# A change to a kernel

A Trainium2 kernel in raw Bass. Each change is traced through the code before it is run; then its result is given, and at the end why.

## The inputs

From the reference program:

~~~python
kernel_name = 'mk_macaron_d1_jaxref_r4_378d84'
~~~

The reference program's inputs, by name, type and shape:

~~~text
L0_attn_x: float32 [4, 1024, 256]
L0_attn_log_dt: float32 [256]
L0_attn_log_A_real: float32 [256, 32]
L0_attn_A_imag: float32 [256, 32]
L0_attn_C_real: float32 [256, 32]
L0_attn_C_imag: float32 [256, 32]
L0_attn_W: float32 [256, 256]
L0_attn_b: float32 [256]
L0_ffn_w1_w: float32 [1024, 256]
L0_ffn_w1_s: float32 [1024]
L0_ffn_w2_w: float32 [1024, 256]
L0_ffn_w2_s: float32 [1024]
L0_ffn_h1_w: float32 [1024, 1024]
L0_ffn_h1_s: float32 [1024]
L0_ffn_h2_w: float32 [1024, 1024]
L0_ffn_h2_s: float32 [1024]
L0_ffn_w3_w: float32 [256, 1024]
L0_ffn_w3_s: float32 [256]
~~~

## The kernel

This version passes the check below. Parts that the changes do not touch are left out, as marked.

~~~python
# ... lines 1 to 3 stand in the diff
from concourse import mybir
P = 128
D = 256
HID = 1024
KH = HID // P
B = 4
L = 1024
NB = L // P
NT = B * NB
CH = 512
TPC = CH // P
NC = B * L // CH
PASSES = 2 * NC
# ... lines 17 to 21 left out
F16 = mybir.dt.float16
# ... lines 23 to 26 left out
E0, E1, E2 = 10, 7, 8
EQ = 12
EX, ED, EI, EY, EG, EW = 10, 12, 18, 0, 6, 10
EP, EK, EC = 12, 9, 12
# ... lines 31 to 83 left out
    rows = np.arange(P)[:, None] < 64
# ... lines 85 to 89 left out
H1, H2, REST = 0, 8, 16
MIXED = [("u", 0), ("u", 1), ("u", 2), ("u", 3), ("d", 0), ("u", 4), ("u", 5), ("d", 1), ("u", 6), ("u", 7)]
UPS = [REST + n for n, (what, _) in enumerate(MIXED) if what == "u"]
DOWNS = [REST + n for n, (what, _) in enumerate(MIXED) if what == "d"]
MIXED_GATES = [sum(what == "u" for what, _ in MIXED[:n + 1]) - 1 for n in range(len(MIXED))]
USES = [(what, m, l) for what, m in MIXED for l in range(2 if what == "u" else 1)]
# ... lines 96 to 99 left out
POOL_CASTS = (1, 3, 5, 7, 9)
ACT_CASTS = (0, 2, 4, 6, 8, 10)
def T(i, s):
    return KH + SLOTS * i + s
# ... lines 104 to 109 left out
FIRST = 5
# ... lines 111 to 129 left out
ROUNDS = (range(0, 3), range(3, 4))
RC = 16
FACTORS_HIGH_AT, FACTORS_LOW_AT = T(1, 20), T(1, 23)
# ... lines 133 to 139 stand in the diff
        self.slot = slot
class Strand:
    def __init__(self, steps):
        self.steps, self.at, self.owed, self.over = steps, 0, 0.0, False
    def run(self, slot, time=None):
# ... lines 145 to 156 left out
    def wait_ge(self, sem, n):
        if n > self.seen.get(id(sem), 0):
            self.seen[id(sem)] = n
            self.e.wait_ge(sem, n)
class Chain:
    def __init__(self, e, w, sem):
        self.e, self.w, self.sem, self.n = e, w, sem, 0
# ... lines 164 to 167 left out
    def after(self, n=None):
# ... lines 169 to 178 left out
    def two(self, o, a, f, g, op0, op1):
        self.after()
        return self.done(self.e.tensor_scalar(o, a, f, g, op0, op1))
# ... lines 182 to 210 left out
def build_program(nc, x, w12, wh, w3, sc, s3, bias, wt, ks, cst, cst16, out):
    with ExitStack() as ctx:
        def sb(name, shape, dt=F32):
            return ctx.enter_context(nc.sbuf_tensor(name, shape, dt))
        def sem(name):
            return ctx.enter_context(nc.semaphore(name))
        wall = sb("wall", [P, 22528], F16)
        W12 = wall[:, 0:4096].rearrange("p (h l k n) -> p h l k n", h=2, l=2, k=2)
        WH = wall[:, 4096:20480].rearrange("p (l q k n) -> p l q k n", l=2, q=4, k=KH)
        W3 = wall[:, 20480:22528].rearrange("p (k n) -> p k n", k=KH)
        hab = sb("hab", [P, 2, KH, 2, CH], F16)
        h0 = sb("h0", [P, 2, 2, CH], F16)
        xr = sb("xr", [P, NT, D])
        xnp = sb("xnp", [P, TPC, D])
        sil = sb("sil", [P, 2, CH])
        ht = sb("ht", [P, 3, CH])
        g3 = sb("g3", [P, 3, NB, D])
        arena = sb("arena", [P, 10880])
# ... lines 229 to 234 left out
        scf = sb("scf", [P, 4, KH])
# ... lines 236 to 239 left out
        half = sb("half", [P, TPC])
        bad = sb("bad", [P, 12])
        los = sb("los", [P, N_SPLITS])
        one = sb("one", [P, 1])
        one2 = sb("one2", [P, 1])
# ... lines 245 to 250 stand in the diff
        dft16 = cs[:, C_DA:C_WC].bitcast(F16)
        inv16 = dft16[:, 6 * P:8 * P].rearrange("p (q h n) -> p q h n", q=2, h=2)
        win16 = cs[:, C_WC:C_END].bitcast(F16).rearrange("p (h n) -> p h n", h=2)
        w16 = wts[:, :, :].rearrange("p k n -> p (k n)").bitcast(F16).rearrange("p (h k n) -> p h k n", h=2, k=2)
# ... lines 255 to 269 left out
        s_ = [small[:, 448 + 64 * i:512 + 64 * i] for i in range(9)]
# ... lines 271 to 290 left out
        y16 = [pair16(arena[:, 6144 + 1024 * i:6144 + 1024 * (i + 1)]) for i in range(2)]
        yl_flat, yr_flat = arena[:, 4096:5120], arena[:, 5120:6144]
        yodd = arena[:, 5120:5632]
# ... lines 294 to 299 stand in the diff
        pieces += [(wh[:, 2048 * i:2048 * (i + 1)], wall[:, 4096 + 2048 * i:4096 + 2048 * (i + 1)]) for i in range(8)]
        pieces += [(w3, wall[:, 20480:22528])]
        def stage_of(i):
            k = i % STAGES
            return kt.rearrange("p j d -> p (j d)") if k == 3 else stage[:, 2048 * k:2048 * (k + 1)]
        s_x = [sem(f"s_x{i}") for i in range(NC)]
        s_x0a, s_cst, s_scl, s_ks, s_s3, s_bb, s_wt, s_dft = (sem(f"s_{n}") for n in (
            "x0a", "cst", "scl", "ks", "s3", "bb", "wt", "dft"))
        s_w0 = [sem(f"s_w0{i}") for i in range(2)]
        s_st = [sem(f"s_st{i}") for i in range(STAGES)]
        s_again = [sem(f"s_again{i}") for i in range(2)]
        s_out = [sem(f"s_out{i}") for i in range(NC)]
        s_cast, s_castp, s_cast2, s_same = sem("s_cast"), sem("s_castp"), sem("s_cast2"), sem("s_same")
        s_square, s_cube = sem("s_square"), sem("s_cube")
        s_up, s_hid, s_down = sem("s_up"), sem("s_hid"), sem("s_down")
        s_silu, s_gate, s_gelu, s_hi, s_lo = (sem(f"s_{n}") for n in ("silu", "gate", "gelu", "hi", "lo"))
        s_y, s_xup, s_sc, s_init = sem("s_y"), sem("s_xup"), sem("s_sc"), sem("s_init")
        s_ln, s_lnc, s_rs, s_rsc = sem("s_ln"), sem("s_lnc"), sem("s_rs"), sem("s_rsc")
        s_halved = sem("s_halved")
        s_nrm, s_phi, s_plo, s_t0 = sem("s_nrm"), sem("s_phi"), sem("s_plo"), sem("s_t0")
        s_tr = sem("s_tr")
        s_dve, s_pool = sem("s_dve"), sem("s_pool")
        s_ed, s_sin, s_half = sem("s_ed"), sem("s_sin"), sem("s_half")
        s_xn, s_xhi, s_yhi, s_ghi = sem("s_xn"), sem("s_xhi"), sem("s_yhi"), sem("s_ghi")
        s_pm, s_rnd, s_kt = ([sem(f"s_{n}{e}") for e in range(2)] for n in ("pm", "rnd", "kt"))
        s_spec, s_gd, s_xd, s_xf, s_inv, s_cg, s_proj = (sem(f"s_{n}") for n in (
# ... lines 326 to 331 stand in the diff
            return 3 * KH * i + KH * l + m
        def bank_use(i, what, n=0):
            if what == "up":
                return 34 * i - 2 + USES.index(("u", n // 2, n % 2)) if i else n
            if what == "hid":
                return 16 + 34 * i + n
            return 34 * i + 32 + (USES.index(("d", n, 0)) if i + 1 < PASSES else n)
        def bank_free(n):
            if n < 16:
                return (s_gate if n % 2 else s_silu), n // 2 + 1
            i, s = divmod(n - 16, 34)
            if s < 16:
                return s_lo, tile(i, 1, s) + 1
            what, m, l = USES[s - 16] if i + 1 < PASSES else ("d", s - 16, 0)
            if what == "u":
                return (s_gate if l else s_silu), KH * (i + 1) + m + 1
            return s_xup, 2 * i + m + 1
        def source(p):
            i, s = divmod(p, 3 * KH)
            return ht[:, (KH * i + s) % 3, :] if s < KH else psf[bank_use(i, "hid", s - KH) % MAIN][:, :]
# ... lines 352 to 357 stand in the diff
            return 16 * (i // STAGES + (i % STAGES > 0))
        def cast_of(p):
            return (s_castp, POOL_CASTS.index(p) + 1) if p in POOL_CASTS else (s_cast, ACT_CASTS.index(p) + 1)
        mark, pmark = {}, {}
# ... lines 362 to 477 left out
        def dve_program(e):
# ... lines 479 to 484 left out
            def split_low(p):
                l, m = p // KH % 3, p % KH
                w.wait_ge(s_hi, p + 1)
                e.scalar_tensor_tensor(
                    out=hab[:, buffer(p), m, 1, :], in0=source(p), scalar=2.0 ** E2 if l else 1.0,
                    in1=hab[:, buffer(p), m, 0, :], op0=ALU.mult, op1=ALU.subtract,
                    accum_out=los[:, p:p + 1]).then_inc(s_lo, 1)
            def gate(i, m):
                p = tile(i, 0, m)
# ... lines 494 to 509 stand in the diff
                w.wait_ge(s_y, at + 1)
                if i < NC:
                    w.wait_ge(s_x[i], 16)
                else:
                    w.wait_ge(s_dve, mark["x2", (i - NC) // 2][1])
                e.tensor_tensor(rows, rows, v, ALU.add).then_inc(s_xup, 1)
            def sums(i):
                c, rows = i % NC, rows_of(i)
                for t in range(TPC):
# ... lines 519 to 522 left out
                    else:
                        w.wait_ge(s_dve, mark["x2", c // 2][1])
# ... lines 525 to 701 left out
            def bias_rows(b):
                rows = xr[:, NB * b:NB * (b + 1), :]
# ... lines 704 to 722 left out
            def fixed(i, s):
                time, t = 0, now["slot"]
# ... lines 725 to 728 left out
                if t == KH - 1:
                    w.wait_ge(s_s3, 16)
                    e.tensor_scalar(s3b[:, :], s3b[:, :], 0.5 * 2.0 ** -E2, None, ALU.mult).then_inc(s_sc, 1)
                if t == PROJECTION_AT + 2:
# ... lines 733 to 735 left out
                    time += 700
                if t == TAPS_LOW_AT:
                    time += taps_low()
# ... lines 739 to 744 stand in the diff
                        time += conv_sums((u + 2) // 2, part)
                if 0 <= u + 1 < 2 * B:
                    if s == XFOLD_AT:
# ... lines 748 to 766 left out
                if 0 <= i < PASSES - 1:
                    at_sums, _, at_low = norm_slots(i)
# ... lines 769 to 774 left out
            def slot(i, s):
                now["slot"] = T(i, s)
                quota = (0 if s < 0 else TAPS_BESIDE[s] if i < FIRST - 1 else BESIDE[s]) - fixed(i, s)
                strand.run(now["slot"], quota)
            e.memset(one[:, :], 1.0).then_inc(s_init, 1)
            e.memset(hab[:, 1, 0, 0, :], 0.0).then_inc(s_init, 1)
# ... lines 781 to 783 left out
            for n, e2 in enumerate((-E0, E1 - E0, -E1, -E2)):
                e.tensor_scalar(scf[:, n, :], scr[:, n, :], 2.0 ** e2, None, ALU.mult).then_inc(s_sc, 1)
# ... lines 786 to 788 left out
            for m in range(KH):
                gate(0, m)
                if m:
                    split_low(tile(0, 0, m - 1))
                if m + 1 == KH:
# ... lines 794 to 803 stand in the diff
                            gate(i + 1, m)
                        last = tile(i + 1, 0, MIXED_GATES[n]) - (what == "u" and m + 1 < KH)
                        while behind <= last:
                            split_low(behind)
                            behind += 1
                        if what == "d":
                            down(i, m)
# ... lines 811 to 817 stand in the diff
                    e.tensor_scalar(los[:, :], los[:, :], 1e30, None, ALU.is_lt).then_inc(s_fl, 1)
                    w.wait_ge(s_fl, 2)
                    e.reduce_sum(tot[:, 0:1], los[:, :], AXX).then_inc(s_fl, 1)
                    e.reduce_sum(tot[:, 1:2], bad[:, 0:WEIGHT_PIECES], AXX).then_inc(s_fl, 1)
                    w.wait_ge(s_fl, 4)
                    e.tensor_tensor(tot[:, 0:1], tot[:, 0:1], tot[:, 1:2], ALU.subtract).then_inc(s_fl, 1)
                    for g in range(len(groups(i))):
# ... lines 825 to 831 stand in the diff
            ch = Chain(e, w, s_pool)
            now = {"slot": 0}
            def scales_of(i):
# ... lines 835 to 841 left out
                e.tensor_tensor(r, r, half[:, :], ALU.pow).then_inc(s_rs, 1)
# ... lines 843 to 875 left out
            def first_products(u):
# ... lines 877 to 879 left out
                w.wait_ge(s_dve, mark["xlo", u][1])
                if u:
                    w.wait_ge(s_dve, mark["y", u - 1][1])
                    w.wait_ge(s_inv, 2 * u)
                ch.done(e.tensor_tensor(xf[:, 0], xf[:, 1], xf[:, 2], ALU.add))
                yield 2600
                ch.after()
                total = ch.done(e.tensor_tensor(
# ... lines 888 to 895 stand in the diff
                        tv, xf[:, 0, 0:NB - j], g3[:, 0, j, ds].unsqueeze(1).to_broadcast([P, NB - j, P]), ALU.mult))
                    yield 300 + 2.3 * P * (NB - j)
                    ch.after(k)
                    add = e.tensor_tensor(acc[:, 0, j:NB], acc[:, 0, j:NB], tv, ALU.add)
                    if j + 1 == NB:
                        add.then_inc(s_c0, 1)
# ... lines 902 to 932 left out
            for i in range(PASSES):
                for s in range(SLOTS):
                    now["slot"] = T(i, s)
                    if 0 < i < PASSES - 1 and s == norm_slots(i)[0]:
                        scales_of(i + 1)
                    b = (i - FIRST + 1) // 2
# ... lines 939 to 944 stand in the diff
            def cast_first():
                w.wait_ge(s_w0[0], 16)
                e.activation(W12[:, 0, 0, :, 0:D], first_w[:, 0, :, 0:D], ACT.Copy).then_inc(s_cast, 1)
            def cast(p):
                w.wait_ge(s_st[p % STAGES], st_count(p))
                e.activation(pieces[p][1], stage_of(p), ACT.Copy).then_inc(s_cast, 1)
            def silu(i, m):
                n = KH * i + m
# ... lines 953 to 960 stand in the diff
                if l:
                    w.wait_ge(s_gelu, 2 * KH * i + s - KH + 1)
                else:
                    w.wait_ge(s_gate, KH * i + m + 1)
                e.activation(hab[:, buffer(p), m, 0, :], source(p), ACT.Copy,
                             scale=2.0 ** E2 if l else 1.0).then_inc(s_hi, 1)
            def gelu(i, s):
                l, m = divmod(s, KH)
                bank = source(tile(i, 1, s))
                w.wait_ge(s_hid, 2 * KH * i + s + 1)
                e.activation(bank, bank, ACT.Gelu, scale=scf[:, 2 + l, m:m + 1]).then_inc(s_gelu, 1)
            def high_first(k):
                w.wait_ge(s_t0, k + 1)
                e.activation(h0[:, k, 0, :], pss[k][:, :], ACT.Copy, scale=2.0 ** E0).then_inc(s_phi, 1)
            def norm(i, k):
# ... lines 976 to 978 left out
                rows = xr[:, TPC * (i % NC):TPC * (i % NC + 1), :]
# ... lines 980 to 985 left out
            def tables():
# ... lines 987 to 993 left out
                for q in range(2):
                    e.activation(pb[:, 2 * q, :], pj[q].rearrange("p d h j -> p (d h j)"), ACT.Copy,
                                 scale=2.0 ** EP).then_inc(s_half, 1)
# ... lines 997 to 1077 left out
            def slot(i, s):
                t = T(i, s)
                for p, at in CAST_AT.items():
                    if t == at:
                        cast(p)
                if t == PROJECTION_AT:
                    w.wait_ge(s_wt, 16)
                    e.activation(w16[:, 0].rearrange("p k n -> p (k n)"), wt_raw, ACT.Copy,
                                 scale=2.0 ** EW).then_inc(s_half, 1)
                if s >= 0 and i + 1 < PASSES:
                    for k in range(2):
                        if s == norm_slots(i)[1][k]:
                            norm(i + 1, k)
                for strand in strands:
                    strand.run(t)
                if t == TAPS_HIGH_AT:
                    taps_high()
                if t + 2 in SAME_AT[P_WH:P_W3]:
                    square(SAME_AT.index(t + 2))
                if t in SPECTRUM_COPY_AT:
                    spectrum(SPECTRUM_COPY_AT.index(t))
                u = i - FIRST
                if 0 <= u + 1 < 2 * B:
                    for part in range(2):
                        if s == XN_AT[part]:
                            x_normed(u + 1, part)
                    if s == XHIGH_AT:
                        x_high(u + 1)
                    for n in range(4):
                        if s == XOUT_AT[n]:
                            x_out(u + 1, n)
                if 0 <= u < 2 * B:
                    if s == YHIGH_AT:
                        y_high(u)
                    for half in range(2):
                        if s == YODD_AT[half]:
                            y_odd(u, half)
                        if s == GELU_AT[half]:
                            gelu_high(u, half)
# ... lines 1117 to 1122 left out
            for m in range(KH):
                silu(0, m)
                if m:
                    split_high(tile(0, 0, m - 1))
                if m + 1 == KH:
# ... lines 1128 to 1138 stand in the diff
                            silu(i + 1, m)
                        last = tile(i + 1, 0, MIXED_GATES[n]) - (what == "u" and m + 1 < KH)
                        while behind <= last:
                            split_high(behind)
# ... lines 1143 to 1145 left out
        def pe_program(e):
            w = Waits(e)
            side_free = [None] * 3
            def main(n):
                if n >= MAIN:
                    w.wait_ge(*bank_free(n - MAIN))
                return psf[n % MAIN]
            def side(k, sem, count):
                if side_free[k]:
                    w.wait_ge(*side_free[k])
                side_free[k] = sem, count
                return pss[k]
            def first_rows():
                w.wait_ge(s_cst, 16)
                banks = [side(k, s_plo, k + 1) for k in range(2)]
                for t in range(TPC):
                    w.wait_ge(s_nrm, t + 1)
                    for k in range(2):
# ... lines 1164 to 1174 stand in the diff
                        w.wait_ge(s_cast2, 1)
                    for k in range(2):
                        for part in range(2):
                            if i:
                                w.wait_ge(s_tr, 32 * i)
                            else:
                                w.wait_ge(s_plo if part else s_phi, k + 1)
# ... lines 1182 to 1184 left out
            def hidden(i, l, m, bank, ks):
                ms = slice(P * (m % 2), P * (m % 2 + 1))
                w.wait_ge(*cast_of(P_WH + 4 * l + m // 2))
                for k in ks:
                    p = tile(i, l, k)
                    w.wait_ge(s_lo, p + 1)
                    for part in range(2):
                        ins = e.matmul(bank[:, :], WH[:, l, m // 2, k, ms], hab[:, buffer(p), k, part, :],
# ... lines 1193 to 1198 stand in the diff
                    p = tile(i, 2, k)
                    w.wait_ge(s_lo, p + 1)
                    for part in range(2):
                        ins = e.matmul(bank[:, half:half + D], hab[:, buffer(p), k, part, P * t:P * (t + 1)],
                                       W3[:, k, :], start=(k == 0 and part == 0), stop=(k == KH - 1 and part == 1))
                    if k == KH - 1 and count:
                        ins.then_inc(s_down, 1)
            def rounds(r):
                marks, done = ((pmark, s_pool), (mark, s_dve))[r]
                for n in range(2 * len(ROUNDS[r])):
# ... lines 1209 to 1212 left out
                    bank = side(r, s_kt[r], 4 * (n + 1))
                    for d in range(0, 8, 2):
                        at = 8 * (n % 2) + d
# ... lines 1216 to 1220 left out
            def spectrum(q):
                w.wait_ge(s_dft, 16)
                w.wait_ge(s_dve, mark["k16"][1])
                bank = side(q % 2, s_gd, 2 * q + 1)
# ... lines 1225 to 1232 left out
                bank = side(2, s_gd, 2 * q + 2)
# ... lines 1234 to 1254 left out
            def projection(b, pair):
                w.wait_ge(s_dve, mark["w"][1])
                w.wait_ge(s_dve, mark["glo", 2 * b + 1, 1][1])
                bank = side(pair % 3, s_dve, mark["residual", b, pair][1])
# ... lines 1259 to 1264 left out
            def slot(i, s):
                for strand in strands:
                    strand.run(T(i, s))
                u = i - FIRST
                for n in range(4):
                    if T(i, s) == SPECTRUM_AT[n]:
                        spectrum(n)
                    if 0 <= u + 1 < 2 * B and s == XDFT_AT[n]:
                        x_transform(u + 1, n)
                    if u % 2 == 0 and 0 <= u // 2 - 1 < B and s == PROJECT_AT[n]:
                        projection(u // 2 - 1, n)
                for half in range(2):
                    if 0 <= u < 2 * B and s == INVERSE_AT[half]:
                        inverse(u, half)
            w.wait_ge(s_init, 2)
            for _ in range(WARM):
                e.matmul(psf[-1][:, :], hab[:, 1, 0, 0, 0:P], hab[:, 1, 0, 0, :], start=True, stop=True)
            first_rows()
            for m in range(KH):
# ... lines 1284 to 1290 stand in the diff
                        hidden(i, l, m, banks[m], range(KH - 2))
                    for m in range(EARLY):
                        hidden(i, l, m, banks[m], (KH - 2,))
# ... lines 1294 to 1299 left out
                if i + 1 < PASSES:
                    for n, (what, m) in enumerate(MIXED):
                        if what == "u":
# ... lines 1303 to 1322 stand in the diff
            w = Waits(e)
            def load_piece(p):
                if p >= STAGES:
# ... lines 1326 to 1329 left out
            def load_x(c):
                e.dma_start(xr[:, TPC * c:TPC * (c + 1), :], xv[:, TPC * c:TPC * (c + 1), :]).then_inc(s_x[c], 16)
# ... lines 1332 to 1677 left out
def kernel(**inputs):
# ... lines 1679 to 1702 left out
    args = [nc.dram_tensor(n, v.shape, F16 if v.dtype == np.float16 else F32, kind="ExternalInput").ap()
            for n, v in arrays.items()]
    args.append(nc.dram_tensor("out", (B, L, D), F32, kind="ExternalOutput").ap())
# ... lines 1706 to 1710 left out
~~~

## The check

Each version is built for the chip and then run in the instruction-level simulator with its race detector on. The run must end, and the outputs must be finite and agree with the reference within bounds. A version can fail by a data race, a semaphore race, a deadlock, NaN or inf, wrong values, a read of memory that it has not written, or a refusal by the build. The simulator fills memory that was never written with NaN and refuses most reads of bytes that still belong to an earlier tile. The race detector takes semaphore waits and drains, with what follows from them, as order. Queue order serves between TensorE's matmuls and transposes, except in the row-tile case below; on another engine it does not order a compute instruction's write after an earlier compute instruction's read, whatever the distance. It also counts as data races, when nothing orders them, two engines on one PSUM bank and 32-partition quadrant, reads included; two matmuls from different row tiles of one tiling mode into one bank and quadrant; and two Pool instructions in which different Q7 cores both read or both write the same 16 partitions, the cores being counted from each operand's start partition. A wait on an engine's compute instruction covers its earlier compute instructions. Most reads of SBUF or PSUM bytes last written under another tensor's name are refused, padding included.

## Change 1, to the kernel above

~~~diff
--- before.py
+++ after.py
@@ -1,3 +1,4 @@
+import itertools
 import math
 from contextlib import ExitStack
 import numpy as np
@@ -133,7 +134,56 @@
 SPREAD_AT = ((T(2, 2), T(2, 6), T(2, 11), T(2, 13), T(2, 20), T(2, 23)), (T(2, 8), T(2, 9)))
 HALF_AT = ((T(2, 4), T(2, 9), T(2, 14), T(2, 19), T(3, 4), T(3, 6)), (T(2, 11), T(2, 15)))
 MIX = ((0, 0), (0, 1), (1, 0))
-N_FFN_SPLITS = PASSES * 3 * KH
+FAST = 13
+QD, HF = KH // 2, CH // 2
+ROWS = [m + QD * r for m in range(QD) for r in range(2)]
+G12, G11, G22, G21, T1, T3, T2, T4 = range(8)
+U1, U3, U2 = T1, T3, T2
+WIDE = 7 * HF
+OPERAND = {1: G11, 2: G21, 3: G22, 4: T4, 5: T1, 6: T2, 7: T3}
+T_PARTS = ((G11, T1), (T1, T2), (T2, T4 + 1))
+PART_OF = {g: n for n, (lo, hi) in enumerate(T_PARTS) for g in range(lo, hi)}
+PSUM_TILES = {"keep": None, "first": (2, 6), "middle": (5, 7), "last": (3, 4)}
+def parts(l, q):
+    if l == 2:
+        return ((0, 2), (2, 4)) if q + 1 == QD else ((0, 4),)
+    return T_PARTS if q + 2 >= QD else ((G11, T4 + 1),)
+def splits_before(i, l, q, part):
+    n = 0
+    for at in itertools.product(range(FAST, PASSES), range(3), range(QD)):
+        if at == (i, l, q):
+            return n + part
+        n += len(parts(*at[1:]))
+    return n
+N_FAST_SPLITS = splits_before(PASSES, 0, 0, 0)
+POOL_TURNS = (17, 19, 22), (4, 5)
+SUMS_OF_WEIGHTS_AT = [T(12, s) for s in (9, 10, 11, 13, 14, 15, 16, 17)]
+def by_pool(l, q):
+    return q + 1 < QD if l == 0 else q + 2 < QD
+def turns_before(i, l, q, pool):
+    return sum(3 for at in itertools.product(range(FAST, PASSES), range(2), range(QD))
+               if at < (i, l, q) and by_pool(*at[1:]) == pool)
+def tiles_of(i, l):
+    return [t for q in (0, 2) for t in [("keep", i, l, q)] + [(kind, i, l, q + n) for n in range(2)
+                                                              for kind in ("first", "middle", "last")]]
+def fast_uses():
+    order, banks = [], []
+    for i in range(FAST, PASSES):
+        for l in (1, 2):
+            order += tiles_of(i, l)
+            if not banks:
+                banks = [n % 5 for n in range(len(order))]
+        if i + 1 < PASSES:
+            for what, m in MIXED:
+                order += [("u", i + 1, m, l) for l in range(2)] if what == "u" else [("d", i, m, 0)]
+        else:
+            order += [("d", i, g, 0) for g in range(3)] + [("flag", i, 0, 0)]
+    banks += [n % 8 for n in range(len(order) - len(banks))]
+    return order, banks
+FAST_USES, FAST_BANKS = fast_uses()
+BANK_OF = dict(zip(FAST_USES, FAST_BANKS))
+PLAIN_SPLITS = FAST * 3 * KH
+N_FFN_SPLITS = PLAIN_SPLITS + N_FAST_SPLITS
 N_SPLITS = N_FFN_SPLITS + 1 + 2 + 1 + 2 * B * 5
 class At:
     def __init__(self, slot):
@@ -245,6 +295,17 @@
         one3 = sb("one3", [P, 1])
         tot = sb("tot", [P, 2])
         flag = sb("flag", [1, 1], I32)
+        hab16 = hab[:, :, :, :, :].rearrange("p b k a n -> p (b k a n)")
+        hab32 = hab16.bitcast(F32)
+        stage_ = g3[:, :, :, :].rearrange("p c n d -> p (c n d)")
+        regions = [[a.bitcast(F16) for a in (arena[:, 0:WIDE], arena[:, WIDE:2 * WIDE], arena[:, 2 * WIDE:3 * WIDE],
+                                             stage_[:, 4096:4096 + WIDE])],
+                   [hab16[:, 2 * WIDE * q:2 * WIDE * (q + 1)] for q in range(QD)]]
+        tokens = [arena[:, 5376:7424], arena[:, 7424:9472]]
+        tokens_first = [hab32[:, 4096:6144], hab32[:, 6144:8192]]
+        kept = [ht[:, n, :] for n in range(2)]
+        sums16 = [[a[:, 1024 * n:1024 * (n + 1)].bitcast(F16).rearrange("p (q k n) -> p q k n", q=2, k=QD) for n in range(4)]
+                  for a in (xr[:, 0:16, :].rearrange("p t d -> p (t d)"), stage_)]
         def pair16(flat):
             return flat.bitcast(F16).rearrange("p (h n) -> p h n", h=2)
         ident = cs[:, C_ID:C_ID + P]
@@ -294,6 +355,7 @@
         MAIN, WARM = 5, 14
         psf = [ctx.enter_context(nc.psum_tensor(f"psf{i}", [P, CH], F32)) for i in range(MAIN)]
         pss = [ctx.enter_context(nc.psum_tensor(f"pss{i}", [P, CH], F32)) for i in range(8 - MAIN)]
+        fast_banks = psf + pss
         xv = x.rearrange("b (n p) d -> p (b n) d", p=P)
         ov = out.rearrange("b (n p) d -> p (b n) d", p=P)
         pieces = [(w12[:, 2048 * i:2048 * (i + 1)], wall[:, 2048 * i:2048 * (i + 1)]) for i in range(2)]
@@ -326,6 +388,10 @@
             "spec", "gd", "xd", "xf", "inv", "cg", "proj"))
         s_yodd = sem("s_yt")
         s_c0, s_xb = sem("s_c0"), sem("s_xb")
+        s_tile = {kind: sem(f"s_t{kind}") for kind in PSUM_TILES}
+        s_kept, s_gup, s_glow, s_hiq = (sem(f"s_{n}") for n in ("kept", "gup", "glow", "hiq"))
+        s_u1, s_u23, s_c22, s_c1221, s_loq = (sem(f"s_{n}") for n in ("u1", "u23", "c22", "c1221", "loq"))
+        s_turnp, s_turnd, s_wsum = sem("s_turnp"), sem("s_turnd"), sem("s_wsum")
         s_fl, s_flag = sem("s_fl"), sem("s_flag")
         s_turn, s_moved, s_chain = sem("s_turn"), sem("s_moved"), sem("s_chain")
         def tile(i, l, m):
@@ -352,6 +418,59 @@
         def buffer(p):
             i, s = divmod(p, 3 * KH)
             return (i + (s // KH == 1)) % 2
+        def row(i, m):
+            return ROWS[m] if i >= FAST else m
+        def quad(i, l, q):
+            return 2 * QD * (i - FAST) + QD * (l - 1) + q
+        def released(use):
+            kind, i, a, b = use
+            if kind == "u":
+                return (s_gate if b else s_silu), KH * i + a + 1
+            if kind == "d":
+                return s_xup, 2 * i + a + 1
+            n = quad(i, a, b) + 1
+            return {"keep": (s_kept, (n + 1) // 2), "first": (s_u1, n), "middle": (s_c22, n), "last": (s_c1221, n)}[kind]
+        def fast_tile(*use):
+            return fast_banks[BANK_OF[use]]
+        def up_bank(i, m, l):
+            return fast_tile("u", i, m, l) if i > FAST else psf[bank_use(i, "up", 2 * m + l) % MAIN]
+        def down_bank(i, g):
+            return fast_tile("d", i, g, 0) if i >= FAST else psf[bank_use(i, "down", g) % MAIN]
+        def region(i, l, q):
+            return regions[(i - FAST + (l == 1)) % 2][q]
+        def words(i, l, q):
+            return tokens_first[q % 2] if (i, l) == (FAST, 0) else tokens[q % 2]
+        def at(a, g, n=1):
+            return a[:, HF * g:HF * (g + n)]
+        def two(a, g, step):
+            return a[:, HF * g:].rearrange("p (c n) -> p c n", n=HF)[:, 0:step + 1:step, :]
+        def both(a):
+            return a.rearrange("p (c n) -> p c n", c=2)
+        def spread2(a):
+            return a.unsqueeze(1).to_broadcast([P, 2, HF])
+        def split_of(i, l, q, part=None):
+            return splits_before(i, l, q, len(parts(l, q)) if part is None else part + 1)
+        def words_free(i, l, q):
+            if q >= 2:
+                return s_loq, split_of(i, l, q - 2)
+            if (i, l) in ((FAST, 0), (FAST, 1)):
+                return None
+            return s_loq, (split_of(i, l - 1, q + 2) if l else split_of(i - 1, 2, q + 2))
+        def turned(i, l, q, n):
+            pool = by_pool(l, q)
+            return (s_turnp if pool else s_turnd), turns_before(i, l, q, pool) + n
+        def turn_tokens(e, w, i, l, q, sem):
+            g = words(i, l, q)
+            if l == 0:
+                w.wait_ge(s_gate, KH * i + 2 * q + 2)
+            else:
+                w.wait_ge(s_gup, quad(i, l, q) + 1)
+                w.wait_ge(s_glow, quad(i, l, q) + 1)
+            e.tensor_tensor(both(at(g, T1, 2)), both(at(g, G11, 2)), spread2(at(g, G12)), ALU.subtract).then_inc(sem, 1)
+            w.wait_ge(*turned(i, l, q, 1))
+            e.tensor_tensor(at(g, T2), at(g, T3), at(g, G11), ALU.add).then_inc(sem, 1)
+            w.wait_ge(*turned(i, l, q, 2))
+            e.tensor_tensor(at(g, T4), at(g, G21), at(g, T2), ALU.subtract).then_inc(sem, 1)
         def groups(i):
             return ((0, 2), (2, 1), (3, 1)) if i + 1 == PASSES else ((0, 2), (2, 2))
         def st_count(i):
@@ -494,16 +613,121 @@
                 w.wait_ge(s_up, 2 * (KH * i + m) + 2)
                 w.wait_ge(s_silu, KH * i + m + 1)
                 g = KH * i + m - 3
-                if g >= 0:
+                if i >= FAST:
+                    if free := words_free(i, 0, m // 2):
+                        w.wait_ge(*free)
+                elif g >= 0:
                     w.wait_ge(s_lo, tile(g // KH, 0, g % KH) + 1)
+                out = at(words(i, 0, m // 2), 2 * (m % 2), 2) if i >= FAST else source(p)
+                r = row(i, m)
                 e.scalar_tensor_tensor(
-                    out=source(p), in0=psf[bank_use(i, "up", 2 * m + 1) % MAIN][:, :], scalar=scf[:, 1, m:m + 1],
+                    out=out, in0=up_bank(i, m, 1)[:, :], scalar=scf[:, 1, r:r + 1],
                     in1=sil[:, m % 2, :], op0=ALU.mult, op1=ALU.mult).then_inc(s_gate, 1)
+            def low_quad(i, l, q):
+                g, r = words(i, l, q), region(i, l, q)
+                for n, (lo, hi) in enumerate(parts(l, q)):
+                    k = split_of(i, l, q, n)
+                    a, z = (HF * (lo - (l < 2)), HF * (hi - (l < 2)))
+                    w.wait_ge(s_hiq, k)
+                    c = PLAIN_SPLITS + k - 1
+                    e.scalar_tensor_tensor(
+                        out=r[:, WIDE + a:WIDE + z], in0=at(g, lo, hi - lo), scalar=2.0 ** E2 if l else 1.0,
+                        in1=r[:, a:z], op0=ALU.mult, op1=ALU.subtract, accum_out=los[:, c:c + 1]).then_inc(s_loq, 1)
+            def first_sums(i, l, q):
+                n, g = quad(i, l, q), words(i, l, q)
+                w.wait_ge(s_tile["first"], n + 1)
+                w.wait_ge(s_kept, n // 2 + 1)
+                if free := words_free(i, l, q):
+                    w.wait_ge(*free)
+                e.tensor_tensor(two(g, G11, U1 - G11), both(fast_tile("first", i, l, q)[:, :]),
+                                spread2(at(kept[n // 2 % 2], n % 2)), ALU.add).then_inc(s_u1, 1)
+            def middle_sums(i, l, q):
+                n, g = quad(i, l, q), words(i, l, q)
+                bank = fast_tile("middle", i, l, q)
+                w.wait_ge(s_tile["middle"], n + 1)
+                w.wait_ge(s_u1, n + 1)
+                e.tensor_tensor(both(at(g, U3, 2)), both(bank[:, :]), spread2(at(g, U1)), ALU.add).then_inc(s_u23, 1)
+                w.wait_ge(s_u23, n + 1)
+                e.tensor_tensor(at(g, G22), at(bank, 0), at(g, U2), ALU.add).then_inc(s_c22, 1)
+            def last_sums(i, l, q):
+                n, g = quad(i, l, q), words(i, l, q)
+                w.wait_ge(s_tile["last"], n + 1)
+                w.wait_ge(s_u23, n + 1)
+                e.tensor_tensor(two(g, G12, G21 - G12), both(fast_tile("last", i, l, q)[:, :]), both(at(g, U3, 2)),
+                                ALU.add).then_inc(s_c1221, 1)
+            def sum_weights(n):
+                l, which = divmod(n, 4)
+                a11, a12, a21, a22 = (WH[:, l, 2 * r:2 * r + 2, QD * c:QD * (c + 1), :] for r in range(2) for c in range(2))
+                s1, s2, s3, s4 = (t[:, :, :, :] for t in sums16[l])
+                w.wait_ge(s_castp, len(POOL_CASTS))
+                w.wait_ge(s_cast, len(ACT_CASTS))
+                if n == 0:
+                    for c in range(4):
+                        w.wait_ge(s_out[c], 16 * len(groups(NC + c)))
+                if n == 4:
+                    w.wait_ge(s_dve, mark["products", 2 * B - 1][1])
+                    w.wait_ge(s_c0, 2 * B)
+                if which in (1, 2):
+                    w.wait_ge(s_wsum, n)
+                if which == 0:
+                    e.tensor_tensor(s3, a11, a21, ALU.subtract).then_inc(s_wsum, 1)
+                elif which == 1:
+                    e.tensor_tensor(s2, a22, s3, ALU.subtract).then_inc(s_wsum, 1)
+                elif which == 2:
+                    e.tensor_tensor(s4, a12, s2, ALU.subtract).then_inc(s_wsum, 1)
+                else:
+                    e.scalar_tensor_tensor(out=s1, in0=a21, scalar=-1.0, in1=a22, op0=ALU.mult,
+                                           op1=ALU.subtract).then_inc(s_wsum, 1)
+                return 1300
+            def fast_layer(i, l):
+                s = KH * (l - 1)
+                slot(i, s)
+                slot(i, s + 1)
+                first_sums(i, l, 0)
+                middle_sums(i, l, 0)
+                slot(i, s + 2)
+                last_sums(i, l, 0)
+                slot(i, s + 3)
+                first_sums(i, l, 1)
+                middle_sums(i, l, 1)
+                last_sums(i, l, 1)
+                slot(i, s + 4)
+                low_quad(i, l, 0)
+                first_sums(i, l, 2)
+                middle_sums(i, l, 2)
+                slot(i, s + 5)
+                last_sums(i, l, 2)
+                slot(i, s + 6)
+                low_quad(i, l, 1)
+                first_sums(i, l, 3)
+                middle_sums(i, l, 3)
+                if l == 1:
+                    turn_tokens(e, w, i, l, 2, s_turnd)
+                slot(i, s + 7)
+                last_sums(i, l, 3)
+                low_quad(i, l, 2)
+                if l == 1:
+                    turn_tokens(e, w, i, l, 3, s_turnd)
+                    low_quad(i, l, 3)
+            def fast_mixed(i):
+                for n, (what, m) in enumerate(MIXED):
+                    if what == "u":
+                        gate(i + 1, m)
+                        if i >= FAST and m == 0:
+                            low_quad(i, 2, 3)
+                        if m in (3, 5):
+                            low_quad(i + 1, 0, (m - 3) // 2)
+                    else:
+                        down(i, m)
+                    slot(i, REST + n)
+                low_quad(i + 1, 0, 2)
+                turn_tokens(e, w, i + 1, 0, 3, s_turnd)
+                low_quad(i + 1, 0, 3)
             def down(i, g):
                 t0, n = groups(i)[g]
                 at = 2 * i + g
                 rows = rows_of(i)[:, t0:t0 + n, :]
-                v = psf[bank_use(i, "down", g) % MAIN][:, 0:D * n].rearrange("p (t d) -> p t d", t=n)
+                v = down_bank(i, g)[:, 0:D * n].rearrange("p (t d) -> p t d", t=n)
                 w.wait_ge(s_down, at + 1)
                 w.wait_ge(s_sc, 5)
                 e.tensor_tensor(v, v, s3b[:, :].unsqueeze(1).to_broadcast([P, n, D]), ALU.mult).then_inc(s_y, 1)
@@ -739,6 +963,8 @@
                 for q in range(4):
                     if t == SPECTRUM_OUT_AT[q]:
                         time += spectrum(q)
+                if t in SUMS_OF_WEIGHTS_AT:
+                    time += sum_weights(SUMS_OF_WEIGHTS_AT.index(t))
                 u = i - FIRST
                 for part in range(2):
                     if u >= -1 and (u + 2) // 2 < B and (u % 2 == part or u == -1) and s == SUMS_AT[u % 2][part]:
@@ -794,10 +1020,16 @@
                     split_low(tile(0, 0, m))
                 slot(0, m - KH)
             for i in range(PASSES):
-                for s in range(2 * KH):
-                    split_low(tile(i, 1, s))
-                    slot(i, s)
-                if i + 1 < PASSES:
+                if i >= FAST:
+                    for l in (1, 2):
+                        fast_layer(i, l)
+                else:
+                    for s in range(2 * KH):
+                        split_low(tile(i, 1, s))
+                        slot(i, s)
+                if FAST <= i + 1 < PASSES:
+                    fast_mixed(i)
+                elif i + 1 < PASSES:
                     behind = tile(i + 1, 0, 0)
                     for n, (what, m) in enumerate(MIXED):
                         if what == "u":
@@ -811,7 +1043,9 @@
                         slot(i, REST + n)
                 else:
                     assert strand.over
-                    w.wait_ge(s_lo, N_FFN_SPLITS)
+                    low_quad(i, 2, 3)
+                    w.wait_ge(s_lo, PLAIN_SPLITS)
+                    w.wait_ge(s_loq, N_FAST_SPLITS)
                     ch.after()
                     e.tensor_tensor(los[:, :], los[:, :], los[:, :], ALU.mult).then_inc(s_fl, 1)
                     w.wait_ge(s_fl, 1)
@@ -825,7 +1059,7 @@
                         down(i, g)
                         if g == 0:
                             w.wait_ge(s_fl, 6)
-                            e.tensor_scalar(flag[:, :], pss[0][0:1, 0:1], float(P * N_SPLITS), None,
+                            e.tensor_scalar(flag[:, :], fast_tile("flag", i, 0, 0)[0:1, 0:1], float(P * N_SPLITS), None,
                                             ALU.not_equal).then_inc(s_flag, 1)
         def pool_program(e):
             w = Waits(e)
@@ -888,8 +1122,6 @@
                     acc[:, 0], xf[:, 0], g3[:, 0, 0, ds].unsqueeze(1).to_broadcast([P, NB, P]), ALU.mult))
                 yield 2600
                 for j in range(1, NB):
-                    if j == 2:
-                        w.wait_ge(s_lo, tile(FIRST + u, 0, KH - 1) + 1)
                     tv = tmps[2][:, 0:(NB - j) * P].rearrange("p (n d) -> p n d", n=NB - j)
                     ch.after(total)
                     k = ch.done(e.tensor_tensor(
@@ -939,6 +1171,10 @@
                     if (i - FIRST) % 2 and s == SCALES_AT and 0 <= b < B:
                         conv_scales(b)
                     strand.run(now["slot"], 1700 if s in UPS else 3400)
+                    if i + 1 >= FAST and i + 1 < PASSES and s in POOL_TURNS[0]:
+                        turn_tokens(e, w, i + 1, 0, POOL_TURNS[0].index(s), s_turnp)
+                    if i >= FAST and s in POOL_TURNS[1]:
+                        turn_tokens(e, w, i, 1, POOL_TURNS[1].index(s), s_turnp)
             assert strand.over
         def act_program(e):
             w = Waits(e)
@@ -953,8 +1189,68 @@
                 w.wait_ge(s_sc, 4)
                 w.wait_ge(s_up, 2 * n + 1)
                 w.wait_ge(s_gate, n - 1)
-                e.activation(sil[:, m % 2, :], psf[bank_use(i, "up", 2 * m) % MAIN][:, :], ACT.Silu,
-                             scale=scf[:, 0, m:m + 1]).then_inc(s_silu, 1)
+                r = row(i, m)
+                e.activation(sil[:, m % 2, :], up_bank(i, m, 0)[:, :], ACT.Silu,
+                             scale=scf[:, 0, r:r + 1]).then_inc(s_silu, 1)
+            def keep(i, l, q):
+                n = quad(i, l, q) // 2
+                w.wait_ge(s_tile["keep"], n + 1)
+                if n > 1:
+                    w.wait_ge(s_u1, 2 * n - 2)
+                e.activation(kept[n % 2], fast_tile("keep", i, l, q)[:, :], ACT.Copy).then_inc(s_kept, 1)
+            def gelu_quad(i, l, q):
+                n, g = quad(i, l, q), words(i, l, q)
+                upper, lower = (scf[:, 1 + l, r:r + 1] for r in (q, q + QD))
+                w.wait_ge(s_u1, n + 1)
+                w.wait_ge(s_c1221, n + 1)
+                e.activation(at(g, G12, 2), at(g, G12, 2), ACT.Gelu, scale=upper).then_inc(s_gup, 1)
+                w.wait_ge(s_c22, n + 1)
+                e.activation(at(g, G22, 2), at(g, G22, 2), ACT.Gelu, scale=lower).then_inc(s_glow, 1)
+            def high_quad(i, l, q):
+                g, r = words(i, l, q), region(i, l, q)
+                for n, (lo, hi) in enumerate(parts(l, q)):
+                    a, z = (HF * (lo - (l < 2)), HF * (hi - (l < 2)))
+                    if l == 0:
+                        w.wait_ge(s_gate, KH * i + 2 * q + 2)
+                    else:
+                        w.wait_ge(s_gup, quad(i, l, q) + 1)
+                        w.wait_ge(s_glow, quad(i, l, q) + 1)
+                    if l < 2 and hi > T1:
+                        w.wait_ge(*turned(i, l, q, 1 if hi <= T2 else 3))
+                    e.activation(r[:, a:z], at(g, lo, hi - lo), ACT.Copy,
+                                 scale=2.0 ** E2 if l else 1.0).then_inc(s_hiq, 1)
+            def fast_layer(i, l):
+                s = KH * (l - 1)
+                slot(i, s)
+                slot(i, s + 1)
+                keep(i, l, 0)
+                slot(i, s + 2)
+                gelu_quad(i, l, 0)
+                slot(i, s + 3)
+                gelu_quad(i, l, 1)
+                slot(i, s + 4)
+                keep(i, l, 2)
+                high_quad(i, l, 0)
+                slot(i, s + 5)
+                high_quad(i, l, 1)
+                slot(i, s + 6)
+                gelu_quad(i, l, 2)
+                high_quad(i, l, 2)
+                slot(i, s + 7)
+                gelu_quad(i, l, 3)
+                if l == 1:
+                    high_quad(i, l, 3)
+            def fast_mixed(i):
+                for n, (what, m) in enumerate(MIXED):
+                    if what == "u":
+                        silu(i + 1, m)
+                        if i >= FAST and m == 0:
+                            high_quad(i, 2, 3)
+                        if m in (3, 5):
+                            high_quad(i + 1, 0, (m - 3) // 2)
+                    slot(i, REST + n)
+                high_quad(i + 1, 0, 2)
+                high_quad(i + 1, 0, 3)
             def split_high(p):
                 i, s = divmod(p, 3 * KH)
                 l, m = divmod(s, KH)
@@ -1128,11 +1424,19 @@
                     split_high(tile(0, 0, m))
                 slot(0, m - KH)
             for i in range(PASSES):
-                for s in range(2 * KH):
-                    gelu(i, s)
-                    split_high(tile(i, 1, s))
-                    slot(i, s)
-                if i + 1 < PASSES:
+                if i >= FAST:
+                    for l in (1, 2):
+                        fast_layer(i, l)
+                else:
+                    for s in range(2 * KH):
+                        gelu(i, s)
+                        split_high(tile(i, 1, s))
+                        slot(i, s)
+                if i + 1 == PASSES:
+                    high_quad(i, 2, 3)
+                elif i + 1 >= FAST:
+                    fast_mixed(i)
+                elif i + 1 < PASSES:
                     behind = tile(i + 1, 0, 0)
                     for n, (what, m) in enumerate(MIXED):
                         if what == "u":
@@ -1164,11 +1468,23 @@
                         ins = e.transpose(banks[k][:, P * t:P * (t + 1)], xnp[:, t, P * k:P * (k + 1)], ident)
                         if t + 1 == TPC:
                             ins.then_inc(s_t0, 1)
+            def fast_bank(*use):
+                n, bank = FAST_USES.index(use), BANK_OF[use]
+                behind = [m for m in range(n) if FAST_BANKS[m] == bank]
+                if behind:
+                    w.wait_ge(*released(FAST_USES[behind[-1]]))
+                elif bank < MAIN:
+                    end = bank_use(FAST, "hid")
+                    w.wait_ge(*bank_free(max(m for m in range(end - MAIN, end) if m % MAIN == bank)))
+                else:
+                    w.wait_ge(*side_free[bank - MAIN])
+                return fast_banks[bank]
             def up(i, m):
+                m, seq = row(i, m), m
                 ms = slice(P * (m % 4), P * (m % 4 + 1))
                 w.wait_ge(*cast_of(m // 4))
                 for l in range(2):
-                    bank = main(bank_use(i, "up", 2 * m + l))
+                    bank = fast_bank("u", i, seq, l) if i > FAST else main(bank_use(i, "up", 2 * seq + l))
                     if m > 1:
                         w.wait_ge(s_cast2, l + 2)
                     elif l:
@@ -1193,6 +1509,65 @@
                                        start=(k == 0 and part == 0), stop=(k == KH - 1 and part == 1))
                     if k == KH - 1:
                         ins.then_inc(s_hid, 1)
+            def product(i, l, q, p, out, ks):
+                g = OPERAND[p]
+                ms = slice(P * (q % 2), P * (q % 2 + 1))
+                if p in (3, 5, 6, 7):
+                    w.wait_ge(s_wsum, 4 * l)
+                for k in ks:
+                    w.wait_ge(s_loq, split_of(i, l - 1, k, PART_OF[g] if len(parts(l - 1, k)) == 3 else None))
+                    r = region(i, l - 1, k)
+                    if p in (1, 2, 4):
+                        stationary = WH[:, l - 1, q // 2 + 2 * (p == 4), k + QD * (p != 1), ms]
+                    else:
+                        stationary = sums16[l - 1][{5: 0, 6: 1, 7: 2, 3: 3}[p]][:, q // 2, k, ms]
+                    for part in range(2):
+                        a = WIDE * part + HF * (g - G11)
+                        ins = e.matmul(out, stationary, r[:, a:a + HF], start=(k == 0 and part == 0),
+                                       stop=(k + 1 == QD and part == 1))
+                return ins
+            def halves_of(kind, i, l, q):
+                return ((q, 1), (q + 1, 1)) if kind == "keep" else tuple((q, p) for p in PSUM_TILES[kind])
+            def left(use, bank, ks):
+                _, i, l, _ = use
+                q, p = halves_of(*use)[0]
+                product(i, l, q, p, at(bank, 0), ks)
+            def right(use, bank):
+                kind, i, l, _ = use
+                q, p = halves_of(*use)[1]
+                product(i, l, q, p, at(bank, 1), range(QD)).then_inc(s_tile[kind], 1)
+            def fast_layer(i, l):
+                tiles, s = tiles_of(i, l), KH * (l - 1)
+                early = tiles[:5 if (i, l) == (FAST, 1) else 7]
+                banks = []
+                for k in range(QD - 1):
+                    for n, use in enumerate(early):
+                        if not k:
+                            banks.append(fast_bank(*use))
+                        left(use, banks[n], (k,))
+                    slot(i, s + k)
+                for kinds in (("keep", "first", "last"), ("middle",)):
+                    for n, use in enumerate(early):
+                        if use[0] in kinds:
+                            left(use, banks[n], (QD - 1,))
+                for n, use in enumerate(tiles):
+                    if n >= len(early):
+                        banks.append(fast_bank(*use))
+                        left(use, banks[n], range(QD))
+                    right(use, banks[n])
+                    if n in (0, 5, 9, 11, 13):
+                        slot(i, s + 3 + (0, 5, 9, 11, 13).index(n))
+            def fast_down(i, t, bank, half, rows, count):
+                for m in rows:
+                    q, r = m % QD, m // QD
+                    w.wait_ge(s_loq, split_of(i, 2, q, r if q + 1 == QD else None))
+                    split = region(i, 2, q)
+                    for part in range(2):
+                        a = WIDE * part + CH * r + P * t
+                        ins = e.matmul(bank[:, half:half + D], split[:, a:a + P], W3[:, m, :],
+                                       start=(m == ROWS[0] and part == 0), stop=(m == ROWS[-1] and part == 1))
+                    if m == ROWS[-1] and count:
+                        ins.then_inc(s_down, 1)
             def down(i, t, bank, half, ks, count):
                 w.wait_ge(*cast_of(P_W3))
                 for k in ks:
@@ -1284,7 +1659,9 @@
                 up(0, m)
                 slot(0, m - KH)
             for i in range(PASSES):
-                for l in range(2):
+                for l in (1, 2) if i >= FAST else ():
+                    fast_layer(i, l)
+                for l in range(2) if i < FAST else ():
                     banks = []
                     for m in range(EARLY):
                         banks.append(main(bank_use(i, "hid", KH * l + m)))
@@ -1303,20 +1680,24 @@
                             up(i + 1, m)
                         else:
                             t0, count = groups(i)[m]
-                            bank = main(bank_use(i, "down", m))
+                            bank = fast_bank("d", i, m, 0) if i >= FAST else main(bank_use(i, "down", m))
                             for t in range(t0, t0 + count):
-                                down(i, t, bank, D * (t - t0), range(KH), t + 1 == t0 + count)
+                                if i >= FAST:
+                                    fast_down(i, t, bank, D * (t - t0), ROWS, t + 1 == t0 + count)
+                                else:
+                                    down(i, t, bank, D * (t - t0), range(KH), t + 1 == t0 + count)
                         slot(i, REST + n)
             i = PASSES - 1
-            banks = [main(bank_use(i, "down", g)) for g in range(len(groups(i)))]
-            for t in (0, 2):
-                down(i, t, banks[t // 2], 0, range(KH - 1), False)
+            banks = [fast_bank("d", i, g, 0) for g in range(len(groups(i)))]
+            for rows in (ROWS[:4], ROWS[4:6]):
+                for t in (0, 2, 3):
+                    fast_down(i, t, banks[max(t - 1, 0)], 0, rows, False)
             for g, (t0, n) in enumerate(groups(i)):
                 for t in range(t0, t0 + n):
-                    down(i, t, banks[g], D * (t - t0), (KH - 1,) if t % 2 == 0 else range(KH), t + 1 == t0 + n)
+                    fast_down(i, t, banks[g], D * (t - t0), ROWS if t == 1 else ROWS[6:], t + 1 == t0 + n)
                 if g == 0:
                     w.wait_ge(s_fl, 5)
-                    e.matmul(side(0, s_flag, 1)[0:1, 0:1], tot[:, 0:1], one[:, :], start=True,
+                    e.matmul(fast_bank("flag", i, 0, 0)[0:1, 0:1], tot[:, 0:1], one[:, :], start=True,
                              stop=True).then_inc(s_fl, 1)
             assert all(strand.over for strand in strands)
         def sp_program(e, flagged):
~~~

### Trace

1. Hunks in order.
- Constants: `FAST = 13`, `G12..T4`, `T_PARTS`, split counts, `FAST_USES`/`FAST_BANKS`; `N_FFN_SPLITS` becomes 13·24 + fast splits.
- Views: `regions` and `tokens` on `arena`, `hab`, `g3`; `kept` on `ht`; `sums16` on `xr` and `g3`. `fast_banks = psf + pss`. New semaphores and helper functions.
- DVE: `gate` redirected; `low_quad`, `first_sums`, `middle_sums`, `last_sums`, `sum_weights`, fast loops, end waits.
- Pool: a wait on `s_lo` at `j == 2` removed, turns added.
- ACT: `keep`, `gelu_quad`, `high_quad`.
- PE: `fast_bank`, `product`, fast layers, `fast_down`, flag bank.

2. Is the algebra a right Winograd product? `turn_tokens` gives T1=G11−G12, T3=G22−G12, T2=T3+G11, T4=G21−T2. Weight sums are s1=−(a21+a22), s2=a22−s3, s3=a11−a21, s4=a12−s2. T1 and s1 are both negated, so P5 keeps its sign. T4 is negated, so C21 needs U3+P4, which `last_sums` adds. `first_sums` writes slot 1 = P1+P2 (C11) and slot 4 = P1+P6. `middle_sums` writes slot 5 = P5+U1 and slot 6 = P7+U1, then C22 = P5+slot 6. `last_sums` writes slot 0 = P3+slot 5 and slot 3 = P4+slot 6. All four agree.

3. Is the token order kept? Gate rows 0..511 go to slots 2·(m%2) and the next. Thus tokens 0..255 are "column 2" (G12, G22) and the rest column 1. `fast_down` reads `CH * r + P * t` from a layer-2 split that starts at slot 0, which restores token order. `ROWS` is [0,4,1,5,2,6,3,7]; `gate`, `silu` and `up` all use `row`. `gelu_quad` takes scales q and q+4 from `scf[:, 1 + l]`, rows 2 and 3, as the old `2 + l` did.

4. Shapes. WIDE=1792 covers seven slots, and each quad holds two parts, 3584 f16. Four in `hab16` end at 14336 of 16384. `stage_` ends at 5888 of 6144; tokens end at 9472 of 10880. `sums16` pieces hold 2·4·256 f16 in 1024 words. `two(g, G11, 3)` slices 0:4:3, two entries. The weight slices and their destinations merge along k and n.

5. Split counts. Layers 0 and 1 give 1+1+3+3=8 per pass and layer 2 gives 5: 21 per pass, 63 in all. The `los` column is 312+k−1, from 312 to 374, and the end waits are `PLAIN_SPLITS` and `N_FAST_SPLITS`. ACT and DVE issue quads 0,1,2,3 in that order, so `s_hiq` and `s_loq` count monotonically.

6. Turn counts. Pool does (13,0,0..2) then (13,1,0..1); DVE does (13,0,3), (13,1,2), (13,1,3). `turns_before` counts each separately in that order. T2 waits for turn 1 and T4 for turn 2, so same-engine reads have waits. `high_quad` waits 1 for part (4,6) and 3 for part (6,8).

7. Are `words` reused too early? Gate (14,4) goes to `tokens[0]` and waits for `split_of(14,0,0)`. `low_quad(14,0,0)` is issued at m=3, earlier on DVE. It needs ACT's `high_quad` at m=3, which needs Pool's turn at slot 17, which needs gates 0 and 1. No cycle. Gate (14,2) waits for `split_of(13,2,3)`, issued after gate (14,0). Closed.

8. The first fast tokens have no free wait. Gate (13,0) writes `tokens_first`, which is hab buffer 1. Pass 12 kept its layer-1 outputs there, read by PE in `hidden(12, 1, …)`. The gate waits for `s_up` of (13,0), and PE issues that `up` after those matmuls; the PE waits on `s_lo` also cover DVE and ACT accesses there.

9. Region (13,1) is hab, overlapping those tokens at quads 2 and 3. `high_quad(13,1,·)` waits for `s_gup`, behind `s_u1`, behind PE products that waited for every `s_loq` of layer 0. Region (13,2) returns to arena after PE's layer-1 reads, by the same chain. Region (14,0) is hab again, behind `s_gate` and `s_up`.

10. `kept[n % 2]`: pair n waits `s_u1 >= 2n-2`, exactly both quads of pair n−2. `s_kept >= n // 2 + 1` guards the reader.

11. PSUM. Layer 1 of pass 13 uses banks 0..4, each first waiting `bank_free` of one of the last five old uses; d1's is `s_xup` 2·12+2=26. Tile 5 takes bank 0 after `keep`; tile 13 takes bank 3 after first(q=2). Later tiles trail by eight: u(14,0,0) at index 14 waits for index 6; d0 at 22 waits for 14. The reads released are the last of each bank: `s_c22` for middle, `s_c1221` for last. No two engines meet in one bank.

12. Do start flags spoil the other half? The PSUM page of the Trainium skill says a starting matmul clears written bits over the whole bank, not data. Each left half reaches k=3 before its right half starts. In the last pass t=0 finishes with `ROWS[6:]` before t=1 starts in that bank; t=2 and t=3 have their own banks. Sound.

13. Deadlock in (13,1): PE's five early lefts need `s_loq` of layer 0, issued at the end of pass 12's mixed part. Tile 6 needs `s_u1` 1, issued by DVE after two slots. `first_sums(2)` needs `s_loq` of quad 0, hence ACT's `keep(2)`, hence PE tile 7 in bank 2, hence `s_c22` 1, already done. It moves on.

14. `sum_weights`: n=0 waits for outputs of chunks 0..3 before writing `xr[:, 0:16]`; n=4 waits for DVE's last products and `s_c0` 8 before writing `g3`. PE waits `s_wsum` 4 and 8. ACT's write of `stage_[4096:]` follows `s_gate` (13,7), later on DVE than those waits.

15. The removed Pool wait stood after j=1 had already written `tmps[2]`, so it did not guard that buffer. Nothing printed shows another buffer depending on it.

16. Does the convolution's tail still use arena or pss? For u=8, projection(3, n) runs in pass 13. `PROJECT_AT`, the gelu operand's place and the rest of the arena layout are left out. The printed design leaves layer 1 off pss, and `fast_bank` then waits `side_free`. `high_quad(13,0,0)` into arena follows DVE's waits for products and `s_c0`. Whether `mark["products", 7]` exists by T(12,13) is likewise unprinted.

17. The end: `s_fl` counts 1..5 on DVE, PE makes 6, and the flag is read from `fast_tile("flag", 15, 0, 0)`, the bank PE wrote. Closed.

18. Weighing: no printed line yields a fault. The riskiest new access is `high_quad(13,0,·)` into `arena` during pass 12. It is closed as far as shown by `w.wait_ge(s_gate, …)` behind `w.wait_ge(s_c0, 2 * B)`. Should it fail, a data race against the convolution's tail is likeliest. The forecast is a pass.

Verdict before the run: it passes the check (chance of passing: 69 in 100).

### Result

The version passed the check.

## Why change 1 passed

A near version deadlocked:

~~~text
DeadlockException: Deadlock detected!
simulate(): machine quiescent with 44 timeline(s) still parked — deadlock:
  core 0 I-16244: parked on SemWait { wait: SyncWait { sync_type: semaphore, id: 193, ant_name: Some("s_u1"), wait_mode: sem_ge_imm, wait_value: Some(3), wait_reg: None }, receive_overhead_ns: 29 }
  core 0 I-21999: pa
~~~

From that version to this one:

~~~diff
--- before.py
+++ after.py
@@ -693,6 +693,6 @@
                 last_sums(i, l, 1)
                 slot(i, s + 4)
+                low_quad(i, l, 0)
                 first_sums(i, l, 2)
-                low_quad(i, l, 0)
                 middle_sums(i, l, 2)
                 slot(i, s + 5)
~~~

The place that could most easily break is the order inside `fast_layer` on VectorE. `first_sums(i, l, 2)` overwrites `words(i, l, 2)`, the buffer that quad 0 used, so it waits on `words_free`: `s_loq, split_of(i, l, q - 2)`. For pass 13, layer 1 that is 8 splits of layer 0 plus 1, so `s_loq` >= 9.

The only ninth increment comes from `low_quad(i, l, 0)`, on the same VectorE queue. This version issues it one line before `first_sums(i, l, 2)`. It needs only `s_hiq` from `high_quad(i, l, 0)`, which ScalarE issues after `keep(i, l, 2)` and before its `gelu_quad(i, l, 2)`.

The near version issued `first_sums(i, l, 2)` first, so VectorE waited for an increment queued behind it. The third `s_u1` never came. The message shows a wait for `s_u1` >= 3. The waiter is not named; likely it is TensorE's `fast_bank` for `("last", 13, 1, 3)`, whose bank 3 is released by `("first", 13, 1, 2)`. The rule, a wait cannot be met by a later instruction of its own in-order queue, follows from the code and fits the message.

On a chip. No chip run of this version is shown, and a pass in the simulator leaves that open.

The trace in hindsight. The forecast was right. Step 13 decided it: it followed `s_loq` through ACT's `keep(2)` and PE's tile 7, but omitted that `low_quad(i, l, 0)` stands before `first_sums(i, l, 2)`.

Step 2, "C21 needs U3+P4": in the code's names it is U2+P4, since slot 6 is `U2` and `U3` is slot 5; the slots that the step lists are right.

Step 11, "Later tiles trail by eight": layer 2's first five trail by 4, 4, 4, 4 and 9, and the next three wait on `side_free`. "u(14,0,0) at index 14" is 28 in `FAST_USES`; 14 counts from layer 2's first tile.

Step 13, "issued at the end of pass 12's mixed part": quads 0 and 1 are issued at `m` 3 and 5.

Step 16, "by T(12,13)": `sum_weights(4)` runs at T(12, 14).

Steps 15, 16 and 18 rested on left-out lines; the pass settles those doubts for the simulator.

To carry over. When a change recycles a double buffer under a semaphore wait, find the instruction that makes the awaited count. If it is issued by the same in-order engine, it must stand before the waiting one, as `low_quad(i, l, 0)` does before `first_sums(i, l, 2)`.
